# A change to a kernel

A Trainium2 kernel in raw Bass for eight cores. Each change is traced through the code before it is run; then its result is given, and at the end why.

## The inputs

From the reference program:

~~~python
kernel_name = 'mk_seq_postln_d1_jaxref_1024_d42590'
def setup_inputs(seed: int = 0):
    np.random.seed(seed)
    _w = jnp.asarray
    def _L0_attn_setup():
        import jax, jax.numpy as jnp
        import numpy as np
        NUM_HEADS = 16
        NEG = -1000000000.0
        def _split_heads(t, h):
            *lead, s, hd = t.shape
            return jnp.swapaxes(t.reshape(*lead, s, h, hd // h), -3, -2)
        key = jax.random.key(seed)
        ks = jax.random.split(key, 5)
        B, S, D = (4, 2048, 1024)
        scale = 1.0 / np.sqrt(D)
        return {'x': jax.random.normal(ks[0], (B, S, D), dtype=jnp.float32), 'WQ': jax.random.normal(ks[1], (D, D), dtype=jnp.float32) * scale, 'WK': jax.random.normal(ks[2], (D, D), dtype=jnp.float32) * scale, 'WV': jax.random.normal(ks[3], (D, D), dtype=jnp.float32) * scale, 'WO': jax.random.normal(ks[4], (D, D), dtype=jnp.float32) * scale}
    _L0_attn_in = _L0_attn_setup()
    def _L0_ffn_setup():
        import jax, jax.numpy as jnp
        import numpy as np
        EPS_RMS = 1e-06
        EPS_ACT = 1e-05
        def simple_rms_norm(x):
            ms = jnp.mean(jnp.square(x), axis=-1, keepdims=True)
            return x * jax.lax.rsqrt(ms + EPS_RMS)
        def activation_quant(x):
            absmax = jnp.max(jnp.abs(jax.lax.stop_gradient(x)), axis=-1, keepdims=True)
            scale = 127.0 / jnp.clip(absmax, EPS_ACT, None)
            q = jnp.clip(jnp.round(x * scale), -128.0, 127.0) / scale
            return x + jax.lax.stop_gradient(q - x)
        key = jax.random.key(seed)
        k1, k2, k3 = jax.random.split(key, 3)
        B, S, D_IN, D_OUT = (8, 8192, 1024, 1024)
        x = jax.random.normal(k1, (B, S, D_IN), dtype=jnp.float32)
        w_int8 = jax.random.randint(k2, (D_OUT, D_IN), -128, 128, dtype=jnp.int32)
        weight_scale = jnp.float32(127.0 / 0.06)
        bias = jax.random.normal(k3, (D_OUT,), dtype=jnp.float32) * 0.01
        return {'x': x, 'w_int8': w_int8, 'weight_scale': weight_scale, 'bias': bias}
    _L0_ffn_in = _L0_ffn_setup()
    _d = {
        "L0_attn_x": _L0_attn_in["x"],
        "L0_attn_WQ": _L0_attn_in["WQ"],
        "L0_attn_WK": _L0_attn_in["WK"],
        "L0_attn_WV": _L0_attn_in["WV"],
        "L0_attn_WO": _L0_attn_in["WO"],
        "L0_ffn_w_int8": _L0_ffn_in["w_int8"],
        "L0_ffn_weight_scale": _L0_ffn_in["weight_scale"],
        "L0_ffn_bias": _L0_ffn_in["bias"],
    }
    _x0 = _d["L0_attn_x"]
    _d["L0_attn_x"] = jax.random.normal(jax.random.fold_in(jax.random.key(seed), 1), (16, 2048, 1024), dtype=_x0.dtype)
    del _x0
    return _d
~~~

## The kernel

This version passes the check below. Parts that the changes do not touch are left out, as marked.

~~~python
import numpy as np
from contextlib import ExitStack
import concourse.bass as bass
import concourse.mybir as mybir
from concourse.bass_utils import run_bass_kernel_spmd
F32 = mybir.dt.float32
F16 = mybir.dt.float16
BF16 = mybir.dt.bfloat16
I32 = mybir.dt.int32
AF = mybir.ActivationFunctionType
ALU = mybir.AluOpType
AX = mybir.AxisListType
NCORE = 8
BPC = 2
S = 2048
D = 1024
EXP_SHIFT = -15.0
RNE = 1536.0
NCH = 8
NZ = 4
VS = 66
BASE = 16512
SIZES = (("wq", 16384), ("wk", 16384), ("wv", 16384), ("wo", 16384),
# ... lines 24 to 27 left out
OFF = {}
# ... lines 29 to 33 left out
class Filler:
    def __init__(self, name, ns, ready, pieces, done):
        self.name = name
        self.ns = ns
        self.ready = ready
        self.pieces = pieces
        self.done = done
def build_nc():
    nc = bass.Bass("TRN2", target_bir_lowering=False)
    x_h = nc.dram_tensor("x", [BPC, S, D], F32, kind="ExternalInput")
    xt_h = nc.dram_tensor("xt", [BPC, D, S], F32, kind="ExternalInput")
    wq_h = nc.dram_tensor("wqt", [D, D], F32, kind="ExternalInput")
    wk_h = nc.dram_tensor("wkt", [D, D], F32, kind="ExternalInput")
    wv_h = nc.dram_tensor("wvt", [D, D], F32, kind="ExternalInput")
    wo_h = nc.dram_tensor("wot", [D, D], F32, kind="ExternalInput")
    w8_h = nc.dram_tensor("w8t", [D, D], I32, kind="ExternalInput")
    ws_h = nc.dram_tensor("wsc", [1, 1], F32, kind="ExternalInput")
    bias_h = nc.dram_tensor("bias", [1, D], F32, kind="ExternalInput")
    y_h = nc.dram_tensor("y", [BPC, S, D], F32, kind="ExternalOutput")
    with ExitStack() as ctx:
        e = ctx.enter_context
        def at(name, shape, dtype, key, skip=0):
            return nc.alloc_sbuf_tensor_at(name, shape, dtype,
                                           offset=OFF[key] + skip)
        WQ = at("WQ", [128, 8192], BF16, "wq")
        WK = at("WK", [128, 8192], BF16, "wk")
        WV = at("WV", [128, 8192], BF16, "wv")
        WO = at("WO", [128, 8192], BF16, "wo")
        W8 = at("W8", [128, 8192], BF16, "w8")
        KT = at("KT", [128, 16384], BF16, "kt")
        VX = at("VX", [128, 16 * 16 * VS], BF16, "vx")
        XT0 = at("XT0", [128, 4096], BF16, "vx", 12 * 16 * VS * 2)
        XT1 = at("XT1", [128, 4096], BF16, "xt")
        QO = at("QO", [128, 8192], BF16, "qo")
        PT = at("PT", [128, 4096], BF16, "pt")
        OS = at("OS", [128, 1024], BF16, "os")
        Z = at("Z", [128, NZ * 1024], F32, "z")
        Q16 = at("Q16", [128, 1024], F16, "q16")
        QB = at("QB", [128, 1024], BF16, "q16")
        O6 = at("O6", [128, 1024], BF16, "q16")
        QT8 = at("QT8", [128, 2048], BF16, "qt8")
        BIAS = at("BIAS", [128, 1024], F32, "bias")
        MASK = at("MASK", [128, 128], BF16, "mask")
        IOT = at("IOT", [128, 128], I32, "iot")
        SM = at("SM", [128, 256], F32, "sm")
        EB = SM[:, 160:161]
        WS127 = SM[:, 161:162]
        WSB = SM[:, 162:163]
        NHALF = SM[:, 164:166]
        RINV = SM[:, 168:184]
        ps = e(nc.psum_tensor("ps", [128, 4096], F32))
        sem = {k: e(nc.semaphore("sem_" + k)) for k in
               ("t", "v", "s", "m", "x0a", "x0b", "xt", "xv", "wo", "w8", "cb", "bi")}
        for j in range(4):
            sem["wk%d" % j] = e(nc.semaphore("sem_wk%d" % j))
            sem["wq%d" % j] = e(nc.semaphore("sem_wq%d" % j))
        for j in range(2):
            sem["wv%d" % j] = e(nc.semaphore("sem_wv%d" % j))
        for j in range(8):
            sem["ot%d" % j] = e(nc.semaphore("sem_ot%d" % j))
        sem["tr"] = e(nc.semaphore("sem_tr"))
        for j in range(NZ):
            sem["xl%d" % j] = e(nc.semaphore("sem_xl%d" % j))
            sem["ys%d" % j] = e(nc.semaphore("sem_ys%d" % j))
# ... lines 98 to 101 left out
        def emit(engine, fn):
            ops[engine].append(fn)
        def bump(key, n=1):
            count[key] += n
            return (key, count[key])
        def wait(engine, *toks):
            for key, val in toks:
                if known[engine].get(key, 0) >= val:
                    continue
                known[engine][key] = val
                emit(engine, lambda eng, s=sem[key], val=val:
                     eng.wait_ge(s, val))
        def ap(t, off, *dims):
            return bass.AP(t, off, [list(d) for d in dims])
        def wslice(w_h, W, c0, c1, key):
            def f(eng):
                src = ap(w_h, c0, (D, 128), (128 * D, 8), (1, c1 - c0))
                dst = ap(W, c0, (8192, 128), (1024, 8), (1, c1 - c0))
                eng.dma_start(dst, src).then_inc(sem[key], 16)
            emit("g", f)
            return bump(key, 16)
        def xt_load(dst_t, g, k0, k1, key):
            b, qc = g // 4, g % 4
            def f(eng):
                src = ap(xt_h, b * D * S + k0 * 128 * S + qc * 512,
                         (S, 128), (128 * S, k1 - k0), (1, 512))
                dst = ap(dst_t, k0 * 512, (4096, 128), (512, k1 - k0),
                         (1, 512))
                eng.dma_start(dst, src).then_inc(sem[key], 16)
            emit("g", f)
            return bump(key, 16)
        tok_xt = {}
# ... lines 134 to 138 left out
        tok_xt[0] = (x0a, x0b)
# ... lines 140 to 147 left out
        tok_xt[1] = (xt_load(XT1, 1, 0, 8, "xt"),)
        tok_w["o"] = wslice(wo_h, WO, 0, 1024, "wo")
        tok_w["8"] = wslice(w8_h, W8, 0, 1024, "w8")
        def f(eng):
            eng.iota(IOT[:, :], [[1, 128]],
                     channel_multiplier=-1).then_inc(sem["m"], 1)
        emit("g", f)
        tok_iota = bump("m")
        def f(eng):
            eng.dma_start(WSB, ap(ws_h, 0, (0, 128), (1, 1))
                          ).then_inc(sem["cb"], 16)
        emit("y", f)
        tok_cb = bump("cb", 16)
        def f(eng):
            eng.memset(EB, EXP_SHIFT)
            eng.memset(NHALF, -0.5)
            eng.memset(ap(VX, 64, (256 * VS, 128), (VS, 12 * 16), (1, 1)),
                       1.0).then_inc(sem["v"], 1)
# ... lines 166 to 168 left out
        def f(eng):
            eng.tensor_single_scalar(MASK[:, :], IOT[:, :], 0.0, ALU.is_ge)
            eng.tensor_scalar(WS127, WSB, 1.0 / 127.0, None,
                              ALU.mult).then_inc(sem["v"], 1)
        consts_fn = f
        ops["v"], vhead = [], ops["v"]
        st = {"now": 0.0, "debt": 0.0, "evac": 0, "open": None, "dve": 0.0,
              "hold": 0.0}
        timed = []
        bg = []
        def later(ns, fn):
            timed.append((st["now"] + ns, len(timed), fn))
        def spend(ns):
            st["now"] += ns
            while True:
                due = [x for x in timed if x[0] <= st["now"]]
                if not due:
                    break
                x = min(due)
                timed.remove(x)
                x[2]()
            while (bg and st["now"] >= st["hold"]
                   and (st["dve"] <= st["now"] or len(bg) > 12)):
                cost, fn = bg.pop(0)
                dve_load(cost)
                fn()
        def dve_load(ns):
            st["dve"] = max(st["dve"], st["now"] - 800.0) + ns
        bank_free = {0: (), 1: ()}
        bank_time = {0: -1.0, 1: -1.0}
        main = []
        def bank_of(n):
            return ps[:, 3072 + n * 512:3072 + n * 512 + 512]
        def take(lst):
            for k, fl in enumerate(lst):
                if fl.ready():
                    return lst.pop(k)
            return None
        def open_bank(fl):
            n = min((0, 1), key=lambda k: bank_time[k])
            wait("t", *bank_free[n])
            return [fl, n, list(fl.pieces(n))]
        def issue(cur):
            fl, n, pieces = cur
            ns, fn = pieces.pop(0)
            fn()
            st["now"] += ns
            if not pieces:
                bank_free[n] = (fl.done(n),)
                bank_time[n] = st["now"]
                if cur is st["open"]:
                    st["open"] = None
            spend(0.0)
            return ns
        def step():
            if st["open"] is None:
                fl = take(main)
                if fl is None:
                    return 0.0
                st["open"] = open_bank(fl)
            return issue(st["open"])
        def fill(budget):
            st["debt"] += budget
            while st["debt"] > 200.0:
                ns = step()
                if ns == 0.0:
                    st["debt"] = 0.0
                    break
                st["debt"] -= ns
        def left():
            n = sum(fl.ns for fl in main)
            if st["open"] is not None:
                n += sum(p[0] for p in st["open"][2])
            return n
        def force(name):
            if st["open"] is not None and st["open"][0].name == name:
                while st["open"] is not None:
                    step()
            for fl in main:
                if fl.name == name:
                    main.remove(fl)
                    cur = open_bank(fl)
                    while cur[2]:
                        issue(cur)
                    return
        def eight(n, lhs, rhs, toks):
            out = bank_of(n)
            def piece(p):
                def go():
                    if p == 0:
                        wait("t", *toks())
                    def f(eng):
                        for kk in (2 * p, 2 * p + 1):
                            mm = eng.matmul(out, lhs(kk), rhs(kk),
                                            start=(kk == 0), stop=(kk == 7),
                                            skip_group_check=True)
                        if p == 3:
                            mm.then_inc(sem["t"], 1)
# ... lines 267 to 271 left out
        def t_tok():
            return ("t", count["t"])
        def evac_engine(g):
            qc = g % 4
            st["evac"] += 1
            i = st["evac"]
            if g < 0:
                return "s" if i % 2 else "v"
            if qc == 0:
                return "s"
            if qc == 1:
                return "s" if i % 2 else "v"
            return "v"
        def copy_out(engine, dst, src, key):
            if engine == "s":
                emit("s", lambda eng: eng.copy(dst, src).then_inc(
                    sem["s"], 1))
            else:
                dve_load(750.0)
                emit("v", lambda eng: eng.tensor_copy(dst, src).then_inc(
                    sem["v"], 1))
            return bump(engine)
        tok_q, tok_k, tok_v = {}, {}, {}
        state = {"g": -1}
        in_v = (0, 2, 5)
        def xt_of(g):
            return XT0 if g in in_v else XT1
        def proj_filler(which, g, i):
            W = WQ if which == "q" else WK
            X = xt_of(g)
            def pieces(n):
                return eight(
                    n,
                    lambda kk: W[:, kk * 1024 + i * 128:
                                 kk * 1024 + i * 128 + 128],
                    lambda kk: X[:, kk * 512:kk * 512 + 512],
                    lambda: (tok_w[which, i // 2],) + tok_xt[g])
            def done(n):
                en = evac_engine(state["g"])
                if which == "q":
                    sl = (g * 8 + i) % 16
                    dst = QO[:, sl * 512:sl * 512 + 512]
                else:
                    c0 = i * 2048 + (g % 4) * 512
                    dst = KT[:, c0:c0 + 512]
                wait(en, t_tok())
                tok = copy_out(en, dst, bank_of(n), en)
                (tok_q if which == "q" else tok_k)[g, i] = tok
                proj_left[g] -= 1
                if proj_left[g] == 0:
                    later(2500.0, lambda: next_xt(g, t))
                t = t_tok()
                return tok
            def ready():
                if g not in tok_xt:
                    return False
                if which == "q" and g >= 2:
                    return wo_left.get(g - 2, 8) == 0
                if which == "k" and g == 4:
                    return state["s_done"].get(3, -1) >= i
                return True
            return Filler((which, g, i), 1728.0, ready, pieces, done)
        def v_filler(g, r, dc):
            X = xt_of(g)
            def pieces(n):
                return eight(
                    n,
                    lambda kk: X[:, kk * 512 + r * 128:
                                 kk * 512 + r * 128 + 128],
                    lambda kk: WV[:, kk * 1024 + dc * 512:
                                  kk * 1024 + dc * 512 + 512],
                    lambda: (tok_w["v", dc],) + tok_xt[g])
            def done(n):
                en = evac_engine(state["g"])
                row = (g % 4) * 4 + r
                dst = ap(VX, row * 16 * VS + dc * 8 * VS, (256 * VS, 128),
                         (VS, 8), (1, 64))
                src = ap(ps, 3072 + n * 512, (4096, 128), (64, 8),
                         (1, 64))
                wait(en, t_tok())
                tok = copy_out(en, dst, src, en)
                tok_v[g, r, dc] = tok
                proj_left[g] -= 1
                t = t_tok()
                if proj_left[g] == 0:
                    later(2500.0, lambda: next_xt(g, t))
                return tok
            def ready():
                if g not in tok_xt:
                    return False
                if g == 4:
                    return state["o_done"].get(3, -1) >= dc * 4 + 3
                return True
            return Filler(("v", g, r, dc), 1728.0, ready, pieces, done)
        proj_left = {g: 24 for g in range(NCH)}
        def next_xt(g, t):
            if g in (2, 5):
                wait("v", t)
                emit("v", lambda eng: eng.memset(
                    ap(VX, 12 * 16 * VS + 64, (256 * VS, 128),
                       (VS, 4 * 16), (1, 1)), 1.0).then_inc(sem["v"], 1))
                tok_ones[g // 4] = bump("v")
            nxt = {0: 2, 1: 3, 3: 4, 4: 6, 6: 7}.get(g)
            if nxt is not None:
                wait("g", t)
                tok_xt[nxt] = (xt_load(xt_of(nxt), nxt, 0, 8,
                                       "xv" if nxt in in_v else "xt"),)
        tok_ones = {}
        def xt5_load(t):
            wait("g", t)
            tok_xt[5] = (xt_load(XT0, 5, 0, 8, "xv"),)
        subs = [(g, 0, 4) for g in range(NCH - 1)]
        subs += [(NCH - 1, 0, 2), (NCH - 1, 2, 2)]
        units = []
        for su, (g, q0, nq) in enumerate(subs):
            first_k = 4 * (g % 4) + q0
            for hp in range(8):
                if nq == 4:
                    kinds = ["d0", "d1", "d2"] + list(range(first_k))
                else:
                    kinds = ["e"] + list(range(0, first_k, 2))
                for kd in kinds:
                    units.append((su, hp, kd))
        tok_exp, tok_pv, tok_mask = {}, {}, {}
        tok_oe, tok_ot = {}, {}
        def s_matmuls(u):
            su, hp, kd = units[u]
            g, q0, nq = subs[su]
            k0 = 4 * (g % 4) + q0
# ... lines 401 to 412 left out
        def emit_s(u):
# ... lines 414 to 423 left out
            if u >= 2:
                wait("t", tok_exp[u - 2])
            else:
                wait("t", tok_const)
            sl = (g * 8 + hp) % 16
            def f(eng):
                for k, c0, q0, n in mm:
                    for s_ in range(2):
                        p0 = 64 * s_
                        last = eng.matmul(
                            ps[:, (u % 2) * 1024 + s_ * 512 + c0:
                               (u % 2) * 1024 + s_ * 512 + c0 + n],
                            KT[p0:p0 + 64, hp * 2048 + k * 128:
                               hp * 2048 + k * 128 + 128],
                            QO[p0:p0 + 64, sl * 512 + q0:
                               sl * 512 + q0 + n],
                            start=True, stop=True, skip_group_check=True)
                last.then_inc(sem["t"], 1)
            emit("t", f)
            tok = bump("t")
            if u + 1 == len(units) or units[u + 1][1] != hp:
                state["s_done"][su] = hp
            wait("s", tok)
            if u >= 4:
                wait("s", tok_pv[u - 4])
# ... lines 449 to 466 left out
            if kd in ("d0", "d1", "d2", "e"):
                wait("g", tok_exp[u], tok_consts2[0])
                m0, step_, nb = {"d0": (0, 128, 1), "d1": (0, 128, 2),
                                 "d2": (256, 128, 1), "e": (0, 256, 2)}[kd]
# ... lines 471 to 473 left out
                emit("g", lambda eng: eng.tensor_tensor(
                    blk, blk, msk, ALU.mult).then_inc(sem["m"], 1))
                tok_mask[u] = bump("m")
            spend(100.0 + 216.0)
# ... lines 478 to 496 left out
        def o_place(su, hp):
            nq = subs[su][2]
            if nq == 4:
                return 2048, 512, False
            return 2048 + ((su * 8 + hp) % 2) * 512, nq * 65, True
        def emit_pv(u, items, last_of_unit):
# ... lines 503 to 515 left out
            o_at, o_head, one = o_place(su, hp)
            wait("t", tok_exp[u])
            for k, _, _ in items:
                key = (b * 4 + k // 4, k % 4, hp // 4)
                force(("v",) + key)
                wait("t", tok_v[key])
                if k >= 12:
                    wait("t", tok_ones[b])
            pt0 = (u % 4) * 1024
            items = list(items)
            def f(eng):
                for j, (k, q, c0) in enumerate(items):
                    for s_ in range(2):
                        h = hp * 2 + s_
                        last = eng.matmul(
                            ps[:, o_at + s_ * o_head + q * 65:
                               o_at + s_ * o_head + q * 65 + 65],
                            PT[:, pt0 + s_ * 512 + c0:
                               pt0 + s_ * 512 + c0 + 128],
                            VX[:, (k * 16 + h) * VS:(k * 16 + h) * VS + 65],
                            start=(n0 + j == 0 and not (one and s_)),
                            stop=(n0 + j == total - 1
                                  and not (one and not s_)),
                            skip_group_check=True)
                last.then_inc(sem["t"], 1)
# ... lines 541 to 550 left out
        def o_out(su, hp):
# ... lines 552 to 561 left out
            if su == 0 and i >= 2:
                out, o_row, o0 = ((O6, 1024, (i - 2) * 512) if i < 4 else
                                  (QT8, 2048, (i - 4) * 512))
            r0 = 168 + (i % 2) * 8
            o_at, o_head, _ = o_place(su, hp)
            def f(eng):
                eng.reciprocal(ap(SM, r0, (256, 128), (4, 2), (1, nq)),
                               ap(ps, o_at + 64, (4096, 128), (o_head, 2),
                                  (65, nq)))
                eng.drain()
                eng.tensor_tensor(
                    ap(out, o0, (o_row, 128), (64, 2), (128, nq), (1, 64)),
                    ap(ps, o_at, (4096, 128), (o_head, 2), (65, nq), (1, 64)),
                    ap(SM, r0, (256, 128), (4, 2), (1, nq), (0, 64)),
                    ALU.mult).then_inc(sem["v"], 1)
            emit("v", f)
            dve_load(1100.0)
            tok_oe[su, hp] = bump("v")
            wait("y", tok_oe[su, hp])
            c0 = ((g * 8 + hp) % 16) * 512 + q0 * 128
            key = "ot%d" % (i % 2 if i >= 8 else i)
            emit("y", lambda eng: eng.dma_start_transpose(
                ap(QO, c0, (8192, 128), (128, nq), (1, 128)),
                out[:, o0:o0 + nq * 128]).then_inc(sem[key], 16))
            tok_ot[su, hp] = bump(key, 16)
            if hp == 7:
                later(5500.0, lambda: state["ot_all"].add(su))
        tok_x, tok_store, tok_sm, tok_q16, tok_qt8 = {}, {}, {}, {}, {}
        tok_sm2, tok_out = {}, {}
        tflag = {"qt8": set(), "resid": set()}
        wo_left = {}
        def zt(n, c0=0, c1=1024):
            z0 = (n % NZ) * 1024
            return Z[:, z0 + c0:z0 + c1]
        def sm(n, c0, c1):
            s0 = (n % 4) * 40
            return SM[:, s0 + c0:s0 + c1]
        def rows(t_h, n):
            g, r = n // 4, n % 4
            return ap(t_h, (g // 4) * S * D + ((g % 4) * 512 + r * 128) * D,
                      (D, 128), (1, D))
        def x_load(n):
            if n >= 4 * NCH:
                return
            if n >= NZ:
                wait("y", tok_store[n - NZ])
            key = "xl%d" % (n % NZ)
            emit("y", lambda eng: eng.dma_start(
                zt(n), rows(x_h, n)).then_inc(sem[key], 16))
            tok_x[n] = bump(key, 16)
        def wo_filler(n, dc):
            g, r = n // 4, n % 4
            su = g if g < NCH - 1 else g + r // 2
            def pieces(m):
                return eight(
                    m,
                    lambda kk: QO[:, ((g * 8 + kk) % 16) * 512 + r * 128:
                                  ((g * 8 + kk) % 16) * 512 + r * 128 + 128],
                    lambda kk: WO[:, kk * 1024 + dc * 512:
                                  kk * 1024 + dc * 512 + 512],
                    lambda: (tok_w["o"],) + tuple(tok_ot[su, h]
                                                  for h in range(8)))
            def done(m):
                wo_left[g] = wo_left.get(g, 8) - 1
                wait("v", t_tok(), tok_x[n])
                dve_load(750.0)
                z = zt(n, dc * 512, dc * 512 + 512)
                emit("v", lambda eng: eng.scalar_tensor_tensor(
                    z, bank_of(m), 1.0, z, ALU.mult, ALU.add
                ).then_inc(sem["v"], 1))
                tok = bump("v")
                if dc == 1:
                    z_stats(n)
                return tok
            return Filler(("wo", n, dc), 1728.0,
                          lambda: su in state["ot_all"] and n in tok_x,
                          pieces, done)
        def z_stats(n):
            def col(j):
                return sm(n, j, j + 1)
            def part(j):
                z = zt(n, j * 512, j * 512 + 512)
                def stats(eng):
                    if j == 0:
                        eng.drain()
                    eng.bn_stats(sm(n, 16 + 6 * j, 22 + 6 * j), z)
                def high(eng):
                    eng.tensor_reduce(col(2 + j), z, AX.X, ALU.max)
                def low(eng):
                    eng.tensor_reduce(col(4 + j), z, AX.X, ALU.min)
                for f in (stats, high, low):
                    bg.append((750.0, lambda f=f: emit("v", f)))
            part(0)
            part(1)
            def f(eng):
                eng.drain()
                eng.bn_aggr(sm(n, 0, 2), sm(n, 16, 28))
                eng.tensor_tensor(col(2), col(2), col(3), ALU.max)
                eng.tensor_tensor(col(4), col(4), col(5), ALU.min)
                eng.drain()
                eng.tensor_scalar(col(30), col(1), 1e-5, None, ALU.add)
                eng.tensor_scalar(col(31), col(1), 1.0 + 1e-6, 1e-11,
                                  ALU.mult, ALU.add)
                eng.tensor_scalar(col(12), col(0), -1.0, None, ALU.mult)
                eng.tensor_scalar(col(8), col(2), col(0), None,
                                  ALU.subtract)
                eng.tensor_scalar(col(4), col(4), col(0), -1.0,
                                  ALU.subtract, ALU.mult)
                eng.drain()
                eng.tensor_tensor(col(9), col(8), col(4),
                                  ALU.max).then_inc(sem["v"], 1)
            def go():
                emit("v", f)
                wait("g", bump("v"))
                emit("g", lambda eng: eng.tensor_tensor(
                    sm(n, 6, 8), sm(n, 30, 32), NHALF, ALU.pow).then_inc(
                        sem["m"], 1))
                tok = bump("m")
                later(1500.0, lambda: bg.insert(0, (1200.0,
                                                    lambda: scales(n, tok))))
            bg.append((1400.0, go))
        def scales(n, tok):
            def col(j):
                return sm(n, j, j + 1)
            wait("v", tok)
            def f(eng):
                eng.tensor_scalar(col(10), col(9), col(7), 1e-5,
                                  ALU.mult, ALU.max)
                eng.drain()
                eng.reciprocal(col(11), col(10))
                eng.tensor_scalar(col(15), col(10), WS127, None, ALU.mult)
                eng.drain()
                eng.tensor_scalar(col(13), col(11), col(7), 127.0,
                                  ALU.mult, ALU.mult)
                eng.drain()
                eng.tensor_scalar(col(14), col(13), col(12), RNE,
                                  ALU.mult, ALU.add).then_inc(sem["v"], 1)
            emit("v", f)
            tok_sm[n] = bump("v")
            later(1500.0, lambda: quant(n))
        def quant(n):
            if n and n - 1 not in tok_qt8:
                later(300.0, lambda: quant(n))
                return
            wait("s", tok_sm[n])
            if n:
                wait("s", tok_qt8[n - 1])
            emit("s", lambda eng: eng.activation(
                Q16[:, :], zt(n), AF.Identity, bias=sm(n, 14, 15),
                scale=sm(n, 13, 14)).then_inc(sem["s"], 1))
            tok_q16[n] = bump("s")
            def integers():
                wait("v", tok_q16[n])
                emit("v", lambda eng: eng.tensor_scalar(
                    QB[:, :], Q16[:, :], -RNE, None, ALU.add).then_inc(
                        sem["v"], 1))
                turn(n, bump("v"))
            later(2200.0, lambda: bg.insert(0, (400.0, integers)))
            def resid(j):
                wait("v", tok_q16[n], tok_bias)
                z = zt(n, j * 512, j * 512 + 512)
                emit("v", lambda eng: eng.scalar_tensor_tensor(
                    z, z, sm(n, 6, 7), BIAS[:, j * 512:j * 512 + 512],
                    ALU.mult, ALU.add))
                if j == 1:
                    tflag["resid"].add(n)
            def queue_resid():
                bg.append((750.0, lambda: resid(0)))
                bg.append((750.0, lambda: resid(1)))
            later(2500.0, queue_resid)
        def turn(n, tok):
            if n >= 2 and n - 2 not in tok_ffn:
                later(300.0, lambda: turn(n, tok))
                return
            wait("y", tok)
            if n >= 2:
                wait("y", tok_ffn[n - 2])
            t0 = (n % 2) * 1024
            emit("y", lambda eng: eng.dma_start_transpose(
                ap(QT8, t0, (2048, 128), (128, 8), (1, 128)),
                QB[:, :]).then_inc(sem["tr"], 16))
            tok_qt8[n] = bump("tr", 16)
            later(4000.0, lambda: tflag["qt8"].add(n))
        tok_ffn = {}
        def ffn_filler(n, dc):
            def pieces(m):
                return eight(
                    m,
                    lambda kk: QT8[:, (n % 2) * 1024 + kk * 128:
                                   (n % 2) * 1024 + kk * 128 + 128],
                    lambda kk: W8[:, kk * 1024 + dc * 512:
                                  kk * 1024 + dc * 512 + 512],
                    lambda: (tok_w["8"], tok_qt8[n]))
            def done(m):
                if dc == 1:
                    tok_ffn[n] = t_tok()
                wait("v", t_tok(), tok_sm[n])
                dve_load(800.0)
                z = zt(n, dc * 512, dc * 512 + 512)
                def f(eng):
                    if dc == 0:
                        eng.drain()
                    eng.scalar_tensor_tensor(
                        z, bank_of(m), sm(n, 15, 16), z, ALU.mult, ALU.add
                    ).then_inc(sem["v"], 1)
                emit("v", f)
                tok = bump("v")
                if dc == 1:
                    y_stats(n)
                return tok
            return Filler(("ffn", n, dc), 1728.0,
                          lambda: n in tflag["qt8"] and n in tflag["resid"],
                          pieces, done)
        def y_stats(n):
            def part(j):
                def f(eng):
                    if j == 0:
                        eng.drain()
                    eng.bn_stats(sm(n, 16 + 6 * j, 22 + 6 * j),
                                 zt(n, j * 512, j * 512 + 512))
                bg.append((750.0, lambda: emit("v", f)))
            part(0)
            part(1)
            def f(eng):
                eng.drain()
                eng.bn_aggr(sm(n, 28, 30), sm(n, 16, 28))
                eng.drain()
                eng.tensor_scalar(sm(n, 30, 31), sm(n, 29, 30), 1e-5, None,
                                  ALU.add).then_inc(sem["v"], 1)
            def go():
                emit("v", f)
                on_act = state["g"] % 4 <= 1
                wait("g", bump("v"))
                def power(eng):
                    i = eng.tensor_tensor(sm(n, 31, 32), sm(n, 30, 31),
                                          SM[:, 164:165], ALU.pow)
                    if on_act:
                        eng.drain()
                        i = eng.tensor_scalar(
                            sm(n, 32, 33), sm(n, 28, 29), sm(n, 31, 32),
                            -1.0, ALU.mult, ALU.mult)
                    i.then_inc(sem["m"], 1)
                emit("g", power)
                tok_sm2[n] = bump("m")
                later(1800.0, lambda: out(n, on_act))
            bg.append((700.0, go))
        def out(n, on_act):
            if on_act:
                wait("s", tok_sm2[n])
                emit("s", lambda eng: eng.activation(
                    zt(n), zt(n), AF.Identity, bias=sm(n, 32, 33),
                    scale=sm(n, 31, 32)).then_inc(sem["s"], 1))
                store(n, bump("s"))
            else:
                def go():
                    wait("v", tok_sm2[n])
                    emit("v", lambda eng: eng.tensor_scalar(
                        zt(n), zt(n), sm(n, 28, 29), sm(n, 31, 32),
                        ALU.subtract, ALU.mult).then_inc(sem["v"], 1))
                    store(n, bump("v"))
                bg.append((900.0, go))
        def store(n, tok):
            wait("y", tok)
            key = "ys%d" % (n % NZ)
            emit("y", lambda eng: eng.dma_start(
                rows(y_h, n), zt(n)).then_inc(sem[key], 16))
            tok_store[n] = bump(key, 16)
            later(4000.0, lambda: x_load(n + NZ))
        state["s_done"], state["o_done"] = {}, {}
        state["ot_all"] = set()
        tok_consts2 = [None]
        ops["v"] = vhead
        emit("v", consts_fn)
        tok_consts2[0] = bump("v")
        for i in range(8):
            main.append(proj_filler("k", 0, i))
            main.append(proj_filler("q", 0, i))
        for dc in range(2):
            for r in range(4):
                main.append(v_filler(0, r, dc))
        while main or st["open"]:
            step()
# ... lines 844 to 850 left out
        def chunk_list(g):
            P = [4 * (g - 1) + r for r in range(4)]
            wo = [[wo_filler(n, dc) for dc in range(2)] for n in P] \
                if g else [[]] * 4
            ff = [[ffn_filler(n, dc) for dc in range(2)] for n in P] \
                if g else [[]] * 4
            if g + 1 < NCH:
                k = [[proj_filler("k", g + 1, i)] for i in range(8)]
                q = [[proj_filler("q", g + 1, i)] for i in range(8)]
                v = [[v_filler(g + 1, r, dc)] for dc in range(2)
                     for r in range(4)]
            else:
                k = q = v = [[]] * 8
            late = []
            if g == 3:
                order = [wo[0], wo[1], k[0], ff[0], wo[2], k[1],
                         ff[1], wo[3], k[2], q[0], ff[2],
                         q[1], k[3], q[2], ff[3], v[0], v[1], q[3],
                         v[2], v[3]]
                late = [v[4], v[5], v[6], v[7], k[4], q[4], k[5], q[5],
                        k[6], q[6], k[7], q[7]]
            else:
                order = [wo[0], wo[1], k[0], k[1], k[2], k[3], ff[0],
                         wo[2], k[4], k[5], ff[1], k[6], wo[3], k[7],
                         v[0], ff[2], v[1], v[2], v[3], ff[3],
                         v[4], v[5], v[6], v[7], q[0], q[1], q[2], q[3]]
                late = [q[4], q[5], q[6], q[7]]
                if g in (2, 5):
                    order, late = order + late, []
            return sum(order, []), sum(late, [])
        def behind(tiles):
            fl = [wo_filler(n, dc) for n in tiles for dc in range(2)]
            fl += [ffn_filler(n, dc) for n in tiles for dc in range(2)]
            return fl
        carry = []
        pairs = {}
        for p in range(len(units) // 2):
            pairs.setdefault(subs[units[2 * p][0]][0], []).append(p)
        npair = len(units) // 2
        def pv_pair(p, gap, between=None):
            if p < 0:
                gap()
                if between is not None:
                    between()
                gap()
                return
            c, d = 2 * p, 2 * p + 1
            cu, cm = pv_lists(c)
            du, dm = pv_lists(d)
            emit_pv(c, cu, not cm)
            if units[c][:2] != units[d][:2]:
                if cm:
                    wait("t", tok_mask[c])
                    emit_pv(c, cm, True)
                gap()
                if between is not None:
                    between()
                emit_pv(d, du, not dm)
            else:
                gap()
                if between is not None:
                    between()
                emit_pv(d, du, not dm)
                if cm:
                    wait("t", tok_mask[c])
                    emit_pv(c, cm, True)
            if dm:
                wait("t", tok_mask[d])
                emit_pv(d, dm, True)
            gap()
        for g in range(NCH):
            state["g"] = g
            mine, late = chunk_list(g)
            if g == NCH - 1:
                mine += behind([4 * g, 4 * g + 1])
            main.extend(carry)
            main.extend(mine)
            carry = late
            todo = 2 * len(pairs[g])
            gaps = [todo]
            def gap():
                fill(left() / max(1, gaps[0]))
                gaps[0] -= 1
            for p in pairs[g]:
                emit_s(2 * p)
                if g % 4 == 3:
                    pv_pair(p - 1, gap, lambda p=p: emit_s(2 * p + 1))
                else:
                    emit_s(2 * p + 1)
                    pv_pair(p - 1, gap)
        state["g"] = NCH
        def gap():
            fill(1728.0)
        pv_pair(npair - 1, gap)
        main.extend(behind([4 * NCH - 2, 4 * NCH - 1]))
        while main or st["open"] or timed or bg:
            if step() == 0.0:
                spend(100.0)
        for n in range(4 * NCH - NZ, 4 * NCH):
            wait("y", tok_store[n])
        @block.tensor
        def _(eng):
            for fn in ops["t"]:
                fn(eng)
        @block.vector
        def _(eng):
            for fn in ops["v"]:
                fn(eng)
        @block.scalar
        def _(eng):
            for fn in ops["s"]:
                fn(eng)
        @block.gpsimd
        def _(eng):
            for fn in ops["g"]:
                fn(eng)
        @block.sync
        def _(eng):
            for fn in ops["y"]:
                fn(eng)
    return nc
_NC_CACHE = None
def kernel(L0_attn_x, L0_attn_WQ, L0_attn_WK, L0_attn_WV, L0_attn_WO,
# ... lines 974 to 983 left out
    bias = np.asarray(L0_ffn_bias, np.float32).reshape(1, D)
    if _NC_CACHE is None:
        _NC_CACHE = build_nc()
# ... lines 987 to 999 left out
~~~

## The check

Each version is built for the chip and then run in the instruction-level simulator with its race detector on. The run must end, and the outputs must be finite and agree with the reference within bounds. A version can fail by a data race, a semaphore race, a deadlock, NaN or inf, wrong values, a read of memory that it has not written, or a refusal by the build. The simulator fills memory that was never written with NaN and refuses most reads of bytes that still belong to an earlier tile.

## Change 1, to the kernel above

~~~diff
--- before.py
+++ after.py
@@ -323,7 +323,7 @@
                 t = t_tok()
                 return tok
             def ready():
-                if g not in tok_xt:
+                if g not in xt_there:
                     return False
                 if which == "q" and g >= 2:
                     return wo_left.get(g - 2, 8) == 0
@@ -357,13 +357,14 @@
                     later(2500.0, lambda: next_xt(g, t))
                 return tok
             def ready():
-                if g not in tok_xt:
+                if g not in xt_there:
                     return False
                 if g == 4:
                     return state["o_done"].get(3, -1) >= dc * 4 + 3
                 return True
             return Filler(("v", g, r, dc), 1728.0, ready, pieces, done)
         proj_left = {g: 24 for g in range(NCH)}
+        xt_there = {0, 1}
         def next_xt(g, t):
             if g in (2, 5):
                 wait("v", t)
@@ -376,10 +377,12 @@
                 wait("g", t)
                 tok_xt[nxt] = (xt_load(xt_of(nxt), nxt, 0, 8,
                                        "xv" if nxt in in_v else "xt"),)
+                later(12000.0, lambda: xt_there.add(nxt))
         tok_ones = {}
         def xt5_load(t):
             wait("g", t)
             tok_xt[5] = (xt_load(XT0, 5, 0, 8, "xv"),)
+            later(12000.0, lambda: xt_there.add(5))
         subs = [(g, 0, 4) for g in range(NCH - 1)]
         subs += [(NCH - 1, 0, 2), (NCH - 1, 2, 2)]
         units = []
@@ -575,7 +578,7 @@
                     ap(SM, r0, (256, 128), (4, 2), (1, nq), (0, 64)),
                     ALU.mult).then_inc(sem["v"], 1)
             emit("v", f)
-            dve_load(1100.0)
+            dve_load(350.0 + 160.0 * nq)
             tok_oe[su, hp] = bump("v")
             wait("y", tok_oe[su, hp])
             c0 = ((g * 8 + hp) % 16) * 512 + q0 * 128
@@ -585,7 +588,7 @@
                 out[:, o0:o0 + nq * 128]).then_inc(sem[key], 16))
             tok_ot[su, hp] = bump(key, 16)
             if hp == 7:
-                later(5500.0, lambda: state["ot_all"].add(su))
+                later(5500.0 if su < len(subs) - 1 else 3800.0, lambda: state["ot_all"].add(su))
         tok_x, tok_store, tok_sm, tok_q16, tok_qt8 = {}, {}, {}, {}, {}
         tok_sm2, tok_out = {}, {}
         tflag = {"qt8": set(), "resid": set()}
@@ -596,10 +599,10 @@
         def sm(n, c0, c1):
             s0 = (n % 4) * 40
             return SM[:, s0 + c0:s0 + c1]
-        def rows(t_h, n):
+        def rows(t_h, n, c0=0, c1=D):
             g, r = n // 4, n % 4
-            return ap(t_h, (g // 4) * S * D + ((g % 4) * 512 + r * 128) * D,
-                      (D, 128), (1, D))
+            return ap(t_h, (g // 4) * S * D + ((g % 4) * 512 + r * 128) * D
+                      + c0, (D, 128), (1, c1 - c0))
         def x_load(n):
             if n >= 4 * NCH:
                 return
@@ -630,29 +633,27 @@
                     z, bank_of(m), 1.0, z, ALU.mult, ALU.add
                 ).then_inc(sem["v"], 1))
                 tok = bump("v")
+                z_half(n, dc)
                 if dc == 1:
                     z_stats(n)
                 return tok
             return Filler(("wo", n, dc), 1728.0,
                           lambda: su in state["ot_all"] and n in tok_x,
                           pieces, done)
+        def z_half(n, j):
+            z = zt(n, j * 512, j * 512 + 512)
+            def stats(eng):
+                eng.drain()
+                eng.bn_stats(sm(n, 16 + 6 * j, 22 + 6 * j), z)
+            def high(eng):
+                eng.tensor_reduce(sm(n, 2 + j, 3 + j), z, AX.X, ALU.max)
+            def low(eng):
+                eng.tensor_reduce(sm(n, 4 + j, 5 + j), z, AX.X, ALU.min)
+            for f in (stats, high, low):
+                bg.append((690.0, lambda f=f: emit("v", f)))
         def z_stats(n):
             def col(j):
                 return sm(n, j, j + 1)
-            def part(j):
-                z = zt(n, j * 512, j * 512 + 512)
-                def stats(eng):
-                    if j == 0:
-                        eng.drain()
-                    eng.bn_stats(sm(n, 16 + 6 * j, 22 + 6 * j), z)
-                def high(eng):
-                    eng.tensor_reduce(col(2 + j), z, AX.X, ALU.max)
-                def low(eng):
-                    eng.tensor_reduce(col(4 + j), z, AX.X, ALU.min)
-                for f in (stats, high, low):
-                    bg.append((750.0, lambda f=f: emit("v", f)))
-            part(0)
-            part(1)
             def f(eng):
                 eng.drain()
                 eng.bn_aggr(sm(n, 0, 2), sm(n, 16, 28))
@@ -679,7 +680,7 @@
                 tok = bump("m")
                 later(1500.0, lambda: bg.insert(0, (1200.0,
                                                     lambda: scales(n, tok))))
-            bg.append((1400.0, go))
+            bg.append((1200.0, go))
         def scales(n, tok):
             def col(j):
                 return sm(n, j, j + 1)
@@ -703,6 +704,9 @@
             if n and n - 1 not in tok_qt8:
                 later(300.0, lambda: quant(n))
                 return
+            if state["g"] % 4 == 3:
+                bg.insert(0, (1000.0, lambda: quant_v(n)))
+                return
             wait("s", tok_sm[n])
             if n:
                 wait("s", tok_qt8[n - 1])
@@ -710,13 +714,23 @@
                 Q16[:, :], zt(n), AF.Identity, bias=sm(n, 14, 15),
                 scale=sm(n, 13, 14)).then_inc(sem["s"], 1))
             tok_q16[n] = bump("s")
+            quantized(n, 2200.0)
+        def quant_v(n):
+            if n:
+                wait("v", tok_qt8[n - 1])
+            emit("v", lambda eng: eng.tensor_scalar(
+                Q16[:, :], zt(n), sm(n, 13, 14), sm(n, 14, 15), ALU.mult,
+                ALU.add).then_inc(sem["v"], 1))
+            tok_q16[n] = bump("v")
+            quantized(n, 0.0)
+        def quantized(n, ns):
             def integers():
                 wait("v", tok_q16[n])
                 emit("v", lambda eng: eng.tensor_scalar(
                     QB[:, :], Q16[:, :], -RNE, None, ALU.add).then_inc(
                         sem["v"], 1))
                 turn(n, bump("v"))
-            later(2200.0, lambda: bg.insert(0, (400.0, integers)))
+            later(ns, lambda: bg.insert(0, (400.0, integers)))
             def resid(j):
                 wait("v", tok_q16[n], tok_bias)
                 z = zt(n, j * 512, j * 512 + 512)
@@ -728,7 +742,7 @@
             def queue_resid():
                 bg.append((750.0, lambda: resid(0)))
                 bg.append((750.0, lambda: resid(1)))
-            later(2500.0, queue_resid)
+            later(ns + 300.0, queue_resid)
         def turn(n, tok):
             if n >= 2 and n - 2 not in tok_ffn:
                 later(300.0, lambda: turn(n, tok))
@@ -766,22 +780,20 @@
                     ).then_inc(sem["v"], 1)
                 emit("v", f)
                 tok = bump("v")
+                y_half(n, dc)
                 if dc == 1:
                     y_stats(n)
                 return tok
             return Filler(("ffn", n, dc), 1728.0,
                           lambda: n in tflag["qt8"] and n in tflag["resid"],
                           pieces, done)
+        def y_half(n, j):
+            def f(eng):
+                eng.drain()
+                eng.bn_stats(sm(n, 16 + 6 * j, 22 + 6 * j),
+                             zt(n, j * 512, j * 512 + 512))
+            bg.append((690.0, lambda: emit("v", f)))
         def y_stats(n):
-            def part(j):
-                def f(eng):
-                    if j == 0:
-                        eng.drain()
-                    eng.bn_stats(sm(n, 16 + 6 * j, 22 + 6 * j),
-                                 zt(n, j * 512, j * 512 + 512))
-                bg.append((750.0, lambda: emit("v", f)))
-            part(0)
-            part(1)
             def f(eng):
                 eng.drain()
                 eng.bn_aggr(sm(n, 28, 30), sm(n, 16, 28))
@@ -806,7 +818,21 @@
                 later(1800.0, lambda: out(n, on_act))
             bg.append((700.0, go))
         def out(n, on_act):
-            if on_act:
+            if n == 4 * NCH - 1:
+                wait("s", tok_sm2[n])
+                emit("s", lambda eng: eng.activation(
+                    zt(n, 0, 512), zt(n, 0, 512), AF.Identity,
+                    bias=sm(n, 32, 33), scale=sm(n, 31, 32)).then_inc(
+                        sem["s"], 1))
+                t0 = bump("s")
+                wait("v", tok_sm2[n])
+                emit("v", lambda eng: eng.tensor_scalar(
+                    zt(n, 512, 1024), zt(n, 512, 1024), sm(n, 28, 29),
+                    sm(n, 31, 32), ALU.subtract, ALU.mult).then_inc(
+                        sem["v"], 1))
+                store(n, bump("v"), 512, 1024)
+                store(n, t0, 0, 512)
+            elif on_act:
                 wait("s", tok_sm2[n])
                 emit("s", lambda eng: eng.activation(
                     zt(n), zt(n), AF.Identity, bias=sm(n, 32, 33),
@@ -820,11 +846,11 @@
                         ALU.subtract, ALU.mult).then_inc(sem["v"], 1))
                     store(n, bump("v"))
                 bg.append((900.0, go))
-        def store(n, tok):
+        def store(n, tok, c0=0, c1=1024):
             wait("y", tok)
             key = "ys%d" % (n % NZ)
             emit("y", lambda eng: eng.dma_start(
-                rows(y_h, n), zt(n)).then_inc(sem[key], 16))
+                rows(y_h, n, c0, c1), zt(n, c0, c1)).then_inc(sem[key], 16))
             tok_store[n] = bump(key, 16)
             later(4000.0, lambda: x_load(n + NZ))
         state["s_done"], state["o_done"] = {}, {}
@@ -875,7 +901,12 @@
                          v[0], ff[2], v[1], v[2], v[3], ff[3],
                          v[4], v[5], v[6], v[7], q[0], q[1], q[2], q[3]]
                 late = [q[4], q[5], q[6], q[7]]
-                if g in (2, 5):
+                if g == NCH - 1:
+                    order = [wo[0], wo[1], ff[0], wo[2], ff[1], wo[3],
+                             ff[2], ff[3]]
+                if g == NCH - 2:
+                    order = [wo[0], wo[1], wo[2]] + order[2:7] + order[8:]
+                if g == 2:
                     order, late = order + late, []
             return sum(order, []), sum(late, [])
         def behind(tiles):
@@ -922,14 +953,18 @@
             state["g"] = g
             mine, late = chunk_list(g)
             if g == NCH - 1:
+                mine += carry
+                carry = []
                 mine += behind([4 * g, 4 * g + 1])
             main.extend(carry)
             main.extend(mine)
             carry = late
-            todo = 2 * len(pairs[g])
-            gaps = [todo]
+            gaps = [2 * len(pairs[g])]
             def gap():
-                fill(left() / max(1, gaps[0]))
+                ns = left() / max(1, gaps[0])
+                if g == NCH - 1:
+                    ns = min(ns, 600.0)
+                fill(ns)
                 gaps[0] -= 1
             for p in pairs[g]:
                 emit_s(2 * p)
@@ -942,10 +977,25 @@
         def gap():
             fill(1728.0)
         pv_pair(npair - 1, gap)
-        main.extend(behind([4 * NCH - 2, 4 * NCH - 1]))
+        last_two = behind([4 * NCH - 2, 4 * NCH - 1])
+        main.extend(last_two)
+        idle = [0]
+        def warm():
+            if idle[0] == 0:
+                wait("t", tok_exp[len(units) - 1], tok_exp[len(units) - 2])
+            idle[0] += 1
+            emit("t", lambda eng: eng.matmul(
+                ps[:, 0:512], WO[:, 0:128], WO[:, 0:512], start=True,
+                stop=True, skip_group_check=True))
         while main or st["open"] or timed or bg:
             if step() == 0.0:
-                spend(100.0)
+                most = {8: 8, 4: 38, 2: 44}.get(
+                    sum(fl in last_two for fl in main), 0)
+                if idle[0] < most:
+                    warm()
+                    spend(216.0)
+                else:
+                    spend(100.0)
         for n in range(4 * NCH - NZ, 4 * NCH):
             wait("y", tok_store[n])
         @block.tensor
~~~

### Trace

**Step 1. The hunks, in order.**
- `proj_filler.ready` and `v_filler.ready` test `xt_there` in place of `tok_xt`.
- `xt_there = {0, 1}` is new. `next_xt` and `xt5_load` add to it 12000 ns later (build-time clock).
- `o_out`: `dve_load` changes. `ot_all` for the last sub-chunk is set after 3800 rather than 5500.
- `rows` gets a column range.
- `z_stats` loses its parts. `z_half(n, dc)` queues bn_stats, max and min per half (SM columns 16..27, 2..5). Costs change.
- `quant`: when `state["g"] % 4 == 3`, `quant_v` on the Vector queue replaces the Scalar activation (Q16, SM columns 13, 14). `quantized` holds the shared tail.
- `y_stats` parts become `y_half`.
- `out`: tile 31 is split between Scalar and Vector, with two stores on `ys3`.
- `chunk_list`: filler orders for g = 5, 6, 7. Carry order and a 600 ns cap at g = 7.
- `warm`: dummy matmuls into `ps[:, 0:512]`.

**Step 2. Can `xt_there` lose a wait?** The fillers still wait on `tok_xt[g]` inside `eight`'s toks, so the set only delays choice. `force` ignores `ready`, but it needs only that `tok_xt[g]` exists, and this is set at the same event as before. The prologue loop handles g = 0 fillers, and 0 is in the set. No ordering is lost.

**Step 3. Filler orders.** For g = 6, `order[2:7]` is k0..k3, ff0, and `order[7]` is wo[2], moved forward, so nothing is dropped. For g = 7, k, q and v are empty, so wo and ff are complete. For g = 5, q(6,4..7) now goes to `late`. Those write QO slots 4..7, last held by chunk 4, whose wo fillers sit in chunk 5's list ahead of them. `xt` 7 is loaded when `proj_left[6]` is 0, and those q fillers lead main in g = 6. XT0 under VX rows 12..15 is last read by chunk 5's projections, and v(7) comes on the same Tensor queue after them, with its evacuation behind `t_tok()`. Parts of `emit_s` and `emit_pv` are left out, so the exact place of each `force` cannot be read.

**Step 4. `z_half` and `y_half`.** wo done (n, 0) emits the z half, then bn_stats comes from `bg` behind `eng.drain()`. The max and min follow that drain. Half 1 has its own drain. `go` is appended after both halves and `f` begins with a drain before `bn_aggr`. In the ffn part, `y_half(n,0)` overwrites columns 16..21, whose reader `bn_aggr` precedes it by many drains. Every read of a fresh Vector result stays behind a drain.

**Step 5. `quant_v`, the writers of its operands.** It reads `sm(n,13,14)`, `sm(n,14,15)` and `zt(n)`. Column 13 is written in `scales` and followed by `eng.drain()`. Column 14 is written by the last instruction there, `eng.tensor_scalar(col(14), ...).then_inc(sem["v"], 1)`, with no drain after it; its token is `tok_sm[n]`. The Scalar path has `wait("s", tok_sm[n])`. `quant_v` has only `wait("v", tok_qt8[n - 1])` and no drain. Does queue order suffice? The Trainium skill's Vector engine page says it does not: a `[P,1]` result used as the next instruction's scalar operand with no semaphore between is read stale, and the pipeline's own DRAIN does not make this safe. The kernel itself places a drain or token at its same-engine reads, and ffn's done even has `wait("v", t_tok(), tok_sm[n])`.

**Step 6. Does the `tok_qt8[n-1]` wait cover it indirectly?** The transpose of n-1 waits for the Vector token of `integers(n-1)`. If that was emitted after `scales(n)`, its count lies above `tok_sm[n]` and orders everything. If it was emitted before, nothing follows. For tile 8 (the first of g = 3), tile 7 was turned in the previous chunk's work. Tile 11's wo[3] comes after ff[1] in the order and two tiles' work after 9, with tile 10's quantisation normally finished several fillers earlier. So for such tiles the wait says nothing about `scales(n)`.

**Step 7. Does another instruction always close the gap?** `scales(n)` charges 1200 ns, then `later(1500.0, quant)`, then `bg.insert(0, ...)` puts `quant_v` first. In that window perhaps one or two `bg` items run. `stats` has a drain, but `high`, `low` and `resid` have none. Projection evacuations in g = 3 are all on Vector (`evac_engine` returns "v" for qc 3) and carry only a wait on `t`. That wait orders an earlier Vector result if the Tensor queue had waited for a later Vector token; through `bank_free` such a wait reaches back about two fillers of 1728 ns plus attention work, longer than the window. `o_out` has a drain but comes once per head pair, 15 units apart in g = 3. Tiles 8..11 and those quantised in g = 7 all take this path, so a window without a drain is likely for at least one. An intervening instruction removes the stale read in the skill's measurement, but it is not a completion wait.

**Step 8. Rest of `quant_v`.** Q16 shares bytes with QB. The transpose of n-1 has finished by `tok_qt8[n-1]`. `integers` waits on `tok_q16[n]`, now a Vector token, a real self-wait. `resid` also waits on it before changing z. `zt(n)` was read behind drains earlier. Two fp32 pointer scalars are legal. All tokens refer to instructions emitted earlier, so no cycle arises.

**Step 9. Tile 31.** `state["g"]` is 8, so `on_act` is true and column 32 is written. Both engines wait on `tok_sm2[31]` and write disjoint halves of z. The two stores add 32 to `ys3`. `tok_store[31]` is the later total, so the last wait needs both in full.

**Step 10. `warm`.** It writes bank 0. The last reader is the exponential of the last unit but one, and `wait("t", tok_exp[...])` covers it before the first dummy. WO was loaded and waited for by the wo fillers. Nothing reads the bank afterwards. This access is ordered.

**Step 11. Forecast.** The one open place is column 14 in `quant_v`: a Vector write and a Vector read with neither `tok_sm[n]` nor a drain between, in chunks 3 and 7. It depends on which background items fall between, but eight or more tiles take the path. A data race on SM is the expected first failure; a pass remains possible if a drain or an indirect token happens to fall in each window.

Verdict before the run: it fails with a data race (chance of passing: 32 in 100).

### Result

The version failed with a data race.

~~~text
RaceCondition: Single-core race (core 0)
READ(SM_63) without proper synchronization with prior op WRITE(SM_63) which is DVE instruction #447, but this READ is only synchronized with DVE instructions through #446.
Prior Instruction I-10534 : DVE TensorScalarPtr out=[dt.float32@SM_63_set+94:[[256, 128], [1, 1]]] in=[dt.float32@SM_63_set+93:[[256, 128], [1, 1]], dt.float32@SM_63_set+92:[[256, 128], [1, 1]], 1536] op0=AluOpType.mult reverse0=False op1=AluOpType.add reverse1=False apply_transpose=False is_tensor_scalar_addr=False is_scalar_tensor_tensor=False is_tensor_tensor_scan=False negate_second_output=False  update:S[sem_v]++1
Current Instruction I-10536 : DVE TensorScalarPtr out=[dt.float16@Q16_56_set:[[1024, 128], [1, 1024]]] in=[dt.float32@Z_55_set+2048:[[4096, 128], [1, 1024]], dt.float32@SM_63_set+93:[[256, 128], [1, 1]], dt.float32@SM_63_set+94:[[256, 128], [1, 1]]] op0=AluOpType.mult reverse0=False op1=AluOpType.add reverse1=False apply_transpose=False is_tensor_scalar_addr=False is_scalar_tensor_tensor=False is_tensor_tensor_scan=False negate_second_output=False  update:S[sem_v]++1
~~~

## Trying a fix

Step 5 found it: DVE #447, I-10534, writes SM offset 94, tile slot 2's column 14 (80 + 14), and `quant_v`'s I-10536 reads it, ordered only through #446. A wait on `tok_sm[n]` restores the Scalar path's edge at the new reader.

~~~diff
--- before.py
+++ after.py
@@ -717,4 +717,5 @@
             quantized(n, 2200.0)
         def quant_v(n):
+            wait("v", tok_sm[n])
             if n:
                 wait("v", tok_qt8[n - 1])
~~~

`tok_sm[n]` is the increment on the column 14 write, so the wait covers that write for every tile on this path. It was emitted earlier on the same queue, so it cannot deadlock, and it adds no build-time cost, so the schedule stays as it was. The other fresh Vector reads printed have drains or tokens. The remaining risk is a later ordering fault in the changed filler lists, split stores or warm matmuls that this race hid. Chance of passing: 85 in 100.

The patched version gave wrong values.

~~~text
output 0 (16, 2048, 1024): relative error 1.413e-01 (under 2e-2 is asked for); farthest at (1, 1174, 1001): 0.1635199934244156 for -3.25344181060791
~~~

### A second try, on top of the first

The first race is gone; it hid another fault. Row 1174 of batch 1 lies in chunk 6's tile 25, and column 1001 in half dc 1, so chunk 7's fillers make it. `open_bank` takes the bank with the lower `bank_time`, which `issue` updates only when a filler ends. A filler forced while another is open therefore takes the open one's bank: its `start` overwrites the partial sum, and the open filler then accumulates onto the forced result. The wait on the forced token, printed in `emit_pv` and likely in `emit_s`, orders the evacuation, so no race shows. Moving `carry`, q(7, 4..7), behind chunk 7's `mine` and capping fill at 600 likely made such a force happen. A repair must keep an open bank reserved; `open_bank` does this for every force.

~~~diff
--- before.py
+++ after.py
@@ -206,5 +206,7 @@
             return None
         def open_bank(fl):
-            n = min((0, 1), key=lambda k: bank_time[k])
+            busy = st["open"][1] if st["open"] is not None else None
+            n = min((k for k in (0, 1) if k != busy),
+                    key=lambda k: bank_time[k])
             wait("t", *bank_free[n])
             return [fl, n, list(fl.pieces(n))]
~~~

A forced filler now gets the other bank, after a wait on that bank's last evacuation, so the open filler's partial sum survives. With nothing open the choice is unchanged. At most one filler is open when a force begins, so two banks suffice, and the awaited evacuation was already emitted, so no cycle arises. The risk is that the wrong tile comes from another inversion in left-out lines, since the message gives only one element. Chance of passing: 84 in 100.

The patched version passed the check.

The pass confirms both repairs together: with the wait alone the values were wrong, and the `open_bank` hunk was not tested alone. Both cure their fault and give up nothing of the change. The second try's "therefore takes the open one's bank" holds for the first force: it raises that bank's `bank_time`, so a second force takes the other bank. Its "likely" about `emit_s` and about what made the force happen rests on left-out lines. The patched version was not run on a chip.

## Why change 1 failed

The first rule comes from the Trainium skill's Vector engine page: a same-engine read of a fresh `[P,1]` scalar needs a semaphore or another closing step. The Scalar queue's `wait("s", tok_sm[n])` protected this read before the change. A chip could quantise with an old bias. The second rule is one of program order: each filler's group fills its whole bank and opens with `start`, so no other filler may start in that bank until the last matmul and the evacuation. The skill's PSUM page says that such a group gives wrong numbers without an error. Before the change nothing in `open_bank` reserved the bank either; the filler order and pacing likely kept a force from meeting an open filler.

The trace in hindsight. Steps 5 and 6 decided the race: column 14 has no drain after its write, and `tok_qt8[n - 1]` covers `scales(n)` only by chance. Step 7 rested on a guess at what falls into the 1500 ns window ("perhaps one or two `bg` items run"); the ids in the message leave room for at most one instruction between the pair. The trace named no second fault, so step 11's "The one open place is column 14 in `quant_v`" was false. Step 2's "it needs only that `tok_xt[g]` exists" was false too, since a forced filler also needs a bank that no open filler holds, and step 3 left the place of each force open; neither asked which bank a forced filler takes while another is open. The wrong values after the first try, and the pass once `open_bank` kept an open bank reserved, show that this was the missing question.

To carry over. When an operation moves onto the queue that produces its per-partition scalars, check that the wait on the producer's token, or a drain after the last scalar's write, moves with it. A wait on the previous tile's transfer covers the new scalars only if the queue that issued that transfer had by then waited, directly or through other queues, for their last write or a later Vector instruction. When a change reorders or slows fillers, check also that one forced ahead of an open one cannot take its PSUM bank: correct waits do not protect a partial sum from program order.
